# A change to a kernel

A Trainium2 kernel in raw Bass. Each change is traced through the code before it is run; then its result is given, and at the end why.

## The inputs

From the reference program:

~~~python
kernel_name = 'mk_cond_resid_d2_seqx_r8_2ae67f'
~~~

The reference program's inputs, by name, type and shape:

~~~text
x: float32 [32, 32, 128]
cond_1024: float32 [32, 128]
L0_cond_w_q: float32 [128, 128]
L0_cond_b_q: float32 [128]
L0_cond_w_k: float32 [128, 128]
L0_cond_b_k: float32 [128]
L0_cond_w_v: float32 [128, 128]
L0_cond_b_v: float32 [128]
L0_cond_w_o: float32 [128, 128]
L0_cond_b_o: float32 [128]
L0_cond_w_f1: float32 [128, 512]
L0_cond_b_f1: float32 [512]
L0_cond_w_f2: float32 [512, 128]
L0_cond_b_f2: float32 [128]
L0_cond_w_ada: float32 [128, 768]
L0_cond_b_ada: float32 [768]
L1_cond_gate_w: float32 [384, 4]
L1_cond_gate_b: float32 [4]
L1_cond_time_w: float32 [128, 8]
L1_cond_time_b: float32 [8]
L1_cond_ew1: float32 [4, 128, 512]
L1_cond_eb1: float32 [4, 512]
L1_cond_ew2: float32 [4, 512, 128]
L1_cond_eb2: float32 [4, 128]
L1_cond_sw1: float32 [128, 512]
L1_cond_sb1: float32 [512]
L1_cond_sw2: float32 [512, 128]
L1_cond_sb2: float32 [128]
~~~

## The kernel

This version passes the check below. Parts that the changes do not touch are left out, as marked.

~~~python
import math
import concourse.bass as bass
from concourse import mybir
from contextlib import ExitStack
B, S, D = 32, 32, 128
H, HD, FF = 16, 8, 512
E = 4
P = 128
TILES = B * S // P
BT = P // S
NG = 2
TG = TILES // NG
GT = TG * P
GB = B // NG
HG = 4
NHG = H // HG
FC = FF // P
VW = HG * HD + HG
SEG = 10
TAIL = S - 2 * SEG
C_ID, C_HM, C_VM, C_WM, C_TRI, C_TINY, C_END = 0, 128, 132, 136, 140, 156, 157
S_SEL, S_MT, S_END = 0, 1024, 1536
K_COND, K_BADA, K_BF1, K_EB1, K_GW, K_TW = 0, 32, 36, 40, 60, 72
K_END = 80
R_QKV, R_BO, R_BF2, R_BG, R_GB, R_TB = 0, 384, 512, 640, 896, 900
R_END = 908
def _beta(a, b):
    return math.exp(math.lgamma(a) + math.lgamma(b) - math.lgamma(a + b))
RATIO = _beta(HD / 2, 0.5) / _beta(D / 2, 0.5)
MAX_ARG = 0.9999899864196777
A = math.atanh(MAX_ARG)
TINY = 1e-30
EPS = 1e-7
def cond_resid_kernel(nc, x, consts, sels, cols, rows, w_ada, w_qkv, w_o, w_f1, w_f2, w_up, w_down, b_down, out):
    f32 = mybir.dt.float32
# ... lines 36 to 41 left out
    with ctx:
        def sb(name, shape, dt=f32):
            return ctx.enter_context(nc.sbuf_tensor(name, shape, dt))
        def sem(name):
            return ctx.enter_context(nc.semaphore(name))
        cst = sb("cst", [P, C_END])
        sel = sb("sel", [B, S_END])
        col = sb("col", [P, K_END])
        row = sb("row", [P, R_END])
        wqkv = sb("wqkv", [P, 3 * D])
        wo = sb("wo", [P, D])
        wf1 = sb("wf1", [P, FF])
        wf2 = sb("wf2", [P, FC, D])
        wdn0 = sb("wdn0", [P, FC, D])
        whi = sb("whi", [P, E + 1, FF], f32r)
        wlo = sb("wlo", [P, E + 1, FF], f32r)
# ... lines 58 to 63 stand in the diff
        silu = sb("silu", [P, B])
        mod = sb("mod", [GB, NG, 2 * E])
        xin = sb("xin", [P, TILES, D])
        x1 = sb("x1", [P, TILES, D])
        xn = sb("xn", [P, TILES, D])
        x3 = xn
        yT = sb("yT", [P, NG, GT])
        ysq = sb("ysq", [P, NG, GT])
        qkv = sb("qkv", [P, TILES, 3 * D])
        qk = sb("qk", [P, TILES, 2 * D])
        vs = sb("vs", [P, TILES, D])
        vrep = sb("vrep", [P, NG, TG * BT, D])
        qsq = [vrep[:, g].rearrange("p r d -> p (r d)")[:, 0:TG * 3 * D] for g in range(NG)]
        vexp = sb("vexp", [P, NG, TG * BT, NHG, VW])
        qT = sb("qT", [P, NG, GT])
        kexp = sb("kexp", [P, NG, TG * BT, HG, S])
        prob = sb("prob", [P, NG, NHG, GT])
        wada = prob[:, 1].rearrange("p n t -> p (n t)")[:, 0:6 * D]
        probT = sb("probT", [P, NG, NHG, GT])
        o = sb("o", [P, TILES, NHG, VW])
        osq = xn
        ain = ysq[:].rearrange("p g (t d) -> p (g t) d", d=D)
        ainT = sb("ainT", [P, NG, GT])
# ... lines 87 to 89 left out
        hsq = kexp[:].rearrange("p g r h s -> p g (r h s)").rearrange("p g (c t) -> p g c t", c=FC)
        hT = (probT, prob)
        x3hi = sb("x3hi", [P, NG, GT], f32r)
        x3lo = sb("x3lo", [P, NG, GT], f32r)
        bst = sb("bst", [P, 2, TILES, 6])
        mv = sb("mv", [P, 2, TILES, 2])
        st = sb("st", [P, 2, 24, TILES])
        heads = sb("heads", [P, NG, 4, 204])
        onrm = sb("onrm", [P, 4, TILES])
        seg = sb("seg", [P, NG, 3, GB])
        agg = sb("agg", [P, NG, 3, GB])
        gl = sb("gl", [GB, NG, 6, E])
        gp = sb("gp", [GB, NG, 2, E * E])
        gs = sb("gs", [GB, NG, 5])
# ... lines 104 to 111 stand in the diff
        hsq_ready hpair_ready hsum_ready hss_mm f_mm x3hi_ready x3lo_ready agg_ready mod_ready gate_mm
# ... lines 113 to 126 stand in the diff
        nc_v, nc_a, nc_t, nc_p = nc.vector, nc.scalar, nc.tensor, nc.gpsimd
        def T(g):
            return slice(g * TG, (g + 1) * TG)
        def tiles(g):
# ... lines 131 to 136 stand in the diff
        vslot = lambda i: vrep[:, i // 4].rearrange("p r d -> p (r d)")[:, (i % 4) * FF:(i % 4 + 1) * FF]
        wup = [vslot(i) for i in range(E + 1)]
# ... lines 139 to 145 left out
        def _(sp):
            for g in range(NG):
                sp.dma_start(xin[:, T(g), :], x[T(g)].rearrange("t p d -> p t d")).then_inc(x_in[g], 16)
            sp.dma_start(row[:], rows.broadcast_to([P, R_END])).then_inc(s["rows_in"], 16)
            sp.dma_start(wqkv[:], w_qkv).then_inc(s["wqkv_in"], 16)
            sp.dma_start(wo[:], w_o).then_inc(s["wmlp_in"], 16)
            sp.dma_start(wf1[:], w_f1).then_inc(s["wmlp_in"], 16)
            sp.dma_start(wf2[:], w_f2.rearrange("p (c d) -> p c d", c=FC)).then_inc(s["wmlp_in"], 16)
            sp.dma_start(bdn[:], b_down).then_inc(s["wmlp_in"], 16)
            def load_up(e):
                sp.dma_start(wup[e], w_up[e]).then_inc(w_in[e], 16)
# ... lines 157 to 162 stand in the diff
                sp.wait_ge(s["v_out"][g], 16)
                for h in range(HG):
                    sp.dma_start(vrep[h * S:(h + 1) * S, g, :, :].rearrange("s (t b) d -> s t b d", b=BT),
                                 v_dram[g].rearrange("(b s) t d -> s t b d", b=BT)).then_inc(vrep_in[g], 16)
            sp.wait_ge(s["vexp_ready"][0], 1)
            for e in range(E):
                load_up(e)
            sp.wait_ge(s["o_mm"][0], 1)
            for e in range(1, E + 1):
                load_down(e)
            sp.wait_ge(s["vexp_ready"][1], 1)
            load_up(E)
            for g in range(NG):
                sp.wait_ge(s["moe_acc"][g], E + 1)
                sp.dma_start(out[T(g)].rearrange("t p d -> p t d"), x3[:, T(g), :]).then_inc(s["stored"], 16)
            sp.wait_ge(s["stored"], 16 * NG)
        @block.vector
        def _(v):
            steps = [0]
            def step(ins):
                ins.then_inc(s["vec_step"], 1)
                steps[0] += 1
            def settle():
                v.wait_ge(s["vec_step"], steps[0])
            def link(ins):
                step(ins)
                settle()
# ... lines 190 to 192 left out
            def adaT_out(_):
                v.wait_ge(s["ada_mm"], 1)
                for j in range(4):
                    nc_v.tensor_scalar(adaT[:, j, :], bank[0][:, j * B:(j + 1) * B],
                                       col[:, K_BADA + j:K_BADA + j + 1], float(j % 2), ALU.add,
                                       ALU.add).then_inc(s["adaT_ready"], 1)
            def adag_out(_):
                v.wait_ge(s["rows_in"], 16)
                v.wait_ge(s["ada_mm"], 2)
                nc_v.tensor_tensor(adag[:], bank[4][0:B, 0:2 * D], row[0:B, R_BG:R_BG + 2 * D],
                                   ALU.add).then_inc(s["adag_ready"], 1)
            def silu_out(_):
                v.wait_ge(s["silu_e"], 1)
                link(nc_v.tensor_scalar(silu[:], silu[:], 1.0, None, ALU.add))
                link(nc_v.reciprocal(silu[:], silu[:]))
                nc_v.tensor_tensor(silu[:], silu[:], col[:, K_COND:K_COND + B], ALU.mult).then_inc(s["silu_ready"], 1)
            def stats(g, j, src):
                for t in tiles(g):
                    step(nc_v.bn_stats(bst[:, j, t, :], src[:, t, :]))
            def mean_square(g, j):
                q = lambda i: st[:, j, i, T(g)]
                settle()
                for t in tiles(g):
# ... lines 216 to 239 stand in the diff
                nc_v.scalar_tensor_tensor(q(13), q(12), 1e-6, mv[:, j, T(g), 1], ALU.mult,
                                          ALU.add).then_inc(s["vals"][g], 1)
            def normalise(g, j, src):
                q = lambda i: st[:, j, i, T(g)]
                v.wait_ge(s["funcs"][g], nth(FUNCS, f"rstd{j}"))
                link(nc_v.reciprocal(q(15), q(14)))
                nc_v.scalar_tensor_tensor(q(16), mv[:, j, T(g), 0], -1.0, q(15), ALU.mult,
                                          ALU.mult).then_inc(s["vals"][g], 1)
                for t in tiles(g)[::2]:
                    nc_v.tensor_scalar(xn[:, t, :], src[:, t, :], mv[:, j, t, 0:1], st[:, j, 15, t:t + 1],
                                       ALU.subtract, ALU.mult).then_inc(s["xn_even"][g], 1)
            def modulate(g, j):
                v.wait_ge(s["trans_mm"][g], nth(TRANS, f"xnT{j}"))
                v.wait_ge(s["adaT_ready"], 4)
                b0 = g * GB
                y3 = yT[:, g, :].rearrange("p (b s) -> p b s", s=S)
                sc = adaT[:, 2 * j + 1, b0:b0 + GB].unsqueeze(2).broadcast_to([P, GB, S])
                sh = adaT[:, 2 * j, b0:b0 + GB].unsqueeze(2).broadcast_to([P, GB, S])
                link(nc_v.tensor_tensor(y3, bk(g, 0)[:, :].rearrange("p (b s) -> p b s", s=S), sc, ALU.mult))
                nc_v.tensor_tensor(y3, y3, sh, ALU.add).then_inc(s["yT_ready"][g], 1)
            def clamp_y(g, j):
                q = lambda i: st[:, j, i, T(g)]
                v.wait_ge(s["funcs"][g], nth(FUNCS, f"y{j}"))
# ... lines 263 to 267 left out
            def project(g):
                v.wait_ge(s["rows_in"], 16)
                for i, t in enumerate(tiles(g)):
                    v.wait_ge(s["qkv_mm"][g], i + 1)
                    nc_v.scalar_tensor_tensor(qkv[:, t, :], bk(g, (i + 2) % 4)[:, 0:3 * D], st[:, 0, 17, t:t + 1],
                                              row[:, R_QKV:R_QKV + 3 * D], ALU.mult, ALU.add).then_inc(s["qkv_ready"][g], 1)
            def head_sums(g):
# ... lines 275 to 277 left out
                nc_v.tensor_reduce(h0[:, n_hd:n_hd + 3 * TG], h0[:, 0:n_hd].rearrange("p (w h) -> p w h", h=H),
                                   X, ALU.add).then_inc(s["vals"][g], 1)
            def head_clamps(g):
                hh = lambda i: heads[:, g, i, :]
                v.wait_ge(s["funcs"][g], nth(FUNCS, "head"))
# ... lines 283 to 286 left out
                nc_v.scalar_tensor_tensor(w3(hh(3)), w3(hh(2)), A,
                                          hh(3)[:, n_hd:n_hd + 3 * TG].unsqueeze(2).broadcast_to([P, 3 * TG, H]),
# ... lines 289 to 291 left out
                nc_v.tensor_tensor(qk[:, T(g), :].rearrange("p t (h d) -> p t h d", d=HD),
                                   qkv[:, T(g), 0:2 * D].rearrange("p t (h d) -> p t h d", d=HD),
# ... lines 294 to 306 stand in the diff
                v.wait_ge(s["o_ready"][g], 2)
                step(nc_v.reciprocal(oo(g, 0).rearrange("p (n h) -> p n h", h=HG), ov[:, :, HG * HD:VW]))
                v.wait_ge(s["osq_ready"][g], 1)
                nc_v.tensor_reduce(oo(g, 1), osq[:, T(g), :].rearrange("p t (h d) -> p (t h) d", d=HD), X,
                                   ALU.add).then_inc(s["vals"][g], 1)
            def heads_out(g):
                v.wait_ge(s["funcs"][g], nth(FUNCS, "out"))
                link(nc_v.reciprocal(oo(g, 3), oo(g, 2)))
                link(nc_v.scalar_tensor_tensor(oo(g, 3), oo(g, 3), A, oo(g, 0), ALU.mult, ALU.min))
                n = TG * NHG
                c = oo(g, 3).rearrange("p (n h) -> p n h", h=HG).unsqueeze(3).broadcast_to([P, n, HG, HD])
                nc_v.tensor_tensor(ain[:, T(g), :].rearrange("p t (n h d) -> p (t n) h d", h=HG, d=HD),
                                   o[:, T(g)].rearrange("p t n w -> p (t n) w")[:, :, 0:HG * HD]
# ... lines 320 to 322 left out
                nc_v.tensor_reduce(onrm[:, 0, T(g)], oo(g, 4).rearrange("p (t h) -> p t h", t=TG), X,
                                   ALU.add).then_inc(s["vals"][g], 1)
            def token_clamp(g):
                v.wait_ge(s["funcs"][g], nth(FUNCS, "tok"))
                link(nc_v.reciprocal(onrm[:, 2, T(g)], onrm[:, 1, T(g)]))
                link(nc_v.tensor_scalar(onrm[:, 2, T(g)], onrm[:, 2, T(g)], A, 1.0 / RATIO, ALU.mult, ALU.min))
            def branch_out(g, j, bnk, mm_done, bias, res):
                n0 = j * TG
                def project_out(t):
                    nc_v.scalar_tensor_tensor(ap[:, t, :], bk(g, bnk)[:, (t % TG) * D:(t % TG + 1) * D],
                                              onrm[:, 2, t:t + 1], row[:, bias:bias + D],
                                              ALU.mult, ALU.add).then_inc(s["ap_ready"][g], 1)
                def gained(t, i):
                    v.wait_ge(s["ap_ready"][g], n0 + i + 1)
                    nc_v.tensor_tensor(gt[:, t, :], ap[:, t, :], gain[:, t, j * D:(j + 1) * D],
                                       ALU.mult).then_inc(s["gt_ready"][g], 1)
                def dot(t, i):
                    v.wait_ge(s["gt_ready"][g], n0 + i + 1)
# ... lines 341 to 347 stand in the diff
                        project_out(t)
                    if 0 <= i - 1 < TG:
# ... lines 350 to 352 left out
                q = lambda i: st[:, j, i, T(g)]
                link(nc_v.tensor_scalar(q(0), q(1), float(D), None, ALU.mult))
                step(nc_v.tensor_scalar(q(3), q(0), -1.0, 1.0, ALU.mult, ALU.add))
            def branch_norm(g, j):
                q = lambda i: st[:, j, i, T(g)]
                v.wait_ge(s["funcs"][g], nth(FUNCS, f"a{j}"))
                step(nc_v.reciprocal(q(22), q(20)))
                step(nc_v.reciprocal(q(23), q(21)))
                settle()
                link(nc_v.tensor_scalar(q(22), q(22), A, 1.0, ALU.mult, ALU.min))
                nc_v.tensor_tensor(q(20), q(22), q(21), ALU.mult).then_inc(s["vals"][g], 1)
            def mobius(g, j, res, dst):
                q = lambda i: st[:, j, i, T(g)]
                v.wait_ge(s["funcs"][g], nth(FUNCS, f"th{j}"))
                step(nc_v.tensor_tensor(q(4), q(22), q(23), ALU.mult))
                step(nc_v.tensor_tensor(q(5), q(22), q(22), ALU.mult))
# ... lines 369 to 379 left out
                nc_v.tensor_tensor(q(3), q(3), q(8), ALU.mult).then_inc(s["vals"][g], 1)
# ... lines 381 to 411 left out
            def hidden_clamp(g):
                v.wait_ge(s["funcs"][g], nth(FUNCS, "h"))
# ... lines 414 to 434 left out
            def gate_logits(g):
                L = lambda i: gl[:, g, i, :]
                v.wait_ge(s["gate_mm"][g], nth(GATES, "logit"))
# ... lines 438 to 441 left out
                nc_v.tensor_reduce(gs[:, g, 0:1], L(0), X, ALU.max, negate=True).then_inc(s["vals"][g], 1)
            def gate_weights(g):
                L = lambda i: gl[:, g, i, :]
                v.wait_ge(s["funcs"][g], nth(FUNCS, "gexp"))
# ... lines 446 to 448 left out
                pj = L(2).unsqueeze(1).broadcast_to([GB, E, E])
                pi = L(2).unsqueeze(2).broadcast_to([GB, E, E])
                m = lambda i: gp[:, g, i, :].rearrange("p (i j) -> p i j", i=E)
                step(nc_v.tensor_tensor(m(0), pj, pi, ALU.is_gt))
                step(nc_v.tensor_tensor(m(1), pj, pi, ALU.is_equal))
                settle()
                link(nc_v.tensor_tensor(m(1), m(1), cst[0:GB, C_TRI:C_TRI + E * E].rearrange("p (i j) -> p i j", i=E),
# ... lines 456 to 458 left out
                link(nc_v.scalar_tensor_tensor(L(4), L(3), 1.5, L(2), ALU.is_lt, ALU.mult))
# ... lines 460 to 463 left out
            def token_weights(g):
                v.wait_ge(s["gate_mm"][g], nth(GATES, "token"))
                nc_v.tensor_tensor(wtok[:, :, T(g)].rearrange("p e t -> p t e"),
                                   bk(g, 3)[:, 8:8 + E * TG].rearrange("p (t e) -> p t e", e=E),
                                   cst[:, C_WM:C_WM + E].unsqueeze(1).broadcast_to([P, TG, E]),
                                   ALU.mult).then_inc(s["wtok_ready"][g], 1)
                v.wait_ge(s["gate_mm"][g], nth(GATES, "transposed"))
                v.wait_ge(s["row_ready"], NG)
                nc_v.tensor_tensor(wT[0:E, g, :], bk(g, WT_SEQ % 3)[0:E, :], sel[0:E, S_MT:S_MT + GT],
                                   ALU.mult).then_inc(s["wT_ready"][g], 1)
            def accumulate(g, e):
                v.wait_ge(s["moe_y"][g], e + 1)
                if e == 0:
# ... lines 477 to 479 left out
                if e < E:
                    for i, t in enumerate(tiles(g)):
                        last = nc_v.scalar_tensor_tensor(x3[:, t, :], bk(g, 3)[:, i * D:(i + 1) * D],
                                                         wtok[:, e, t:t + 1], x3[:, t, :], ALU.mult, ALU.add)
                else:
                    x3g = x3[:, T(g), :].rearrange("p t d -> p (t d)")
                    last = nc_v.tensor_tensor(x3g, bk(g, 3)[:, :], x3g, ALU.add)
                last.then_inc(s["moe_acc"][g], 1)
# ... lines 488 to 598 left out
            acc4(1)
        @block.scalar
# ... lines 601 to 610 stand in the diff
                act(q(8), q(3), ACT.Ln, scale=1.0, bias=1.0)
                act(q(9), q(3), ACT.Ln, scale=-1.0, bias=1.0).then_inc(s["funcs"][g], 1)
            def rstd(g, j):
                q = lambda i: st[:, j, i, T(g)]
                a.wait_ge(s["vals"][g], nth(VALS, f"var{j}"))
                act(q(14), q(13), ACT.Sqrt).then_inc(s["funcs"][g], 1)
            def normalise(g, j, src):
                a.wait_ge(s["vals"][g], nth(VALS, f"nb{j}"))
                for t in tiles(g)[1::2]:
                    act(xn[:, t, :], src[:, t, :], ACT.Identity, scale=st[:, j, 15, t:t + 1],
                        bias=st[:, j, 16, t:t + 1]).then_inc(s["xn_odd"][g], 1)
            def square_y(g, j):
                a.wait_ge(s["yT_ready"][g], j + 1)
                act(ysq[:, g, :], yT[:, g, :], ACT.Square).then_inc(s["ysq_ready"][g], 1)
# ... lines 625 to 636 stand in the diff
                    act(qsq[g][:, i * 3 * D:(i + 1) * 3 * D], qkv[:, t, :], ACT.Square).then_inc(s["qsq_ready"][g], 1)
            def head_norms(g):
                a.wait_ge(s["vals"][g], nth(VALS, "head"))
                act(heads[:, g, 1, :], heads[:, g, 0, :], ACT.Sqrt, bias=tiny).then_inc(s["funcs"][g], 1)
            def copy_qT(g):
# ... lines 642 to 655 stand in the diff
                for i in range(2):
                    t = g * TG + 2 * i
                    act(o[:, t:t + 2].rearrange("p t n w -> p (t n w)"), bk(g, i)[:, 0:2 * NHG * VW],
                        ACT.Copy).then_inc(s["o_ready"][g], 1)
                a.wait_ge(s["o_ready"][g], 2)
                act(osq[:, T(g), :].rearrange("p t (n w) -> p (t n) w", w=HG * HD),
                    o[:, T(g)].rearrange("p t n w -> p (t n) w")[:, :, 0:HG * HD], ACT.Square).then_inc(s["osq_ready"][g], 1)
            def out_norms(g):
                a.wait_ge(s["vals"][g], nth(VALS, "out"))
                act(oo(g, 2), oo(g, 1), ACT.Sqrt, bias=tiny).then_inc(s["funcs"][g], 1)
            def copy_ainT(g):
                a.wait_ge(s["trans_mm"][g], nth(TRANS, "ainT"))
                act(ainT[:, g, :], bk(g, 2)[:, :], ACT.Copy).then_inc(s["ainT_ready"][g], 1)
            def token_norms(g):
                a.wait_ge(s["vals"][g], nth(VALS, "tok"))
                act(onrm[:, 1, T(g)], onrm[:, 0, T(g)], ACT.Sqrt, bias=tiny).then_inc(s["funcs"][g], 1)
            def branch_squares(g, j):
                n0 = j * TG
                def square(i, src, ready, lane, q):
                    t = g * TG + i
                    a.wait_ge(s[ready][g], n0 + i + 1)
                    act(qk[:, t, lane * D:(lane + 1) * D], src[:, t, :], ACT.Square,
                        accum_out=st[:, j, q, t:t + 1]).then_inc(s["sq_done"][g], 1)
# ... lines 679 to 684 left out
                act(st[:, j, 20:22, T(g)], st[:, j, 20:22, T(g)], ACT.Sqrt, bias=tiny).then_inc(s["funcs"][g], 1)
            def tanh_norm(g, j):
                a.wait_ge(s["vals"][g], nth(VALS, f"n{j}"))
                act(st[:, j, 22, T(g)], st[:, j, 20, T(g)], ACT.Tanh).then_inc(s["funcs"][g], 1)
            def branch_scaled(g, j):
                a.wait_ge(s["vals"][g], nth(VALS, f"beta{j}"))
                for t in tiles(g) if j == 0 else tiles(g)[1::2]:
                    act(tmp[:, t, :], gt[:, t, :], ACT.Copy, scale=st[:, j, 3, t:t + 1]).then_inc(s["xtmp_mid"][g], 1)
            def copy_rsb(g):
                a.wait_ge(s["rsb_mm"][g], 1)
                act(rsb[:, g, :], bk(g, 2)[:, :], ACT.Copy).then_inc(s["rsb_ready"][g], 1)
# ... lines 696 to 699 left out
            def hidden_norms(g):
                a.wait_ge(s["hss_mm"][g], 1)
                act(onrm[:, 3, T(g)], bk(g, 1)[:, 0:TG], ACT.Sqrt, bias=tiny).then_inc(s["funcs"][g], 1)
            def x3_high(g):
                a.wait_ge(s["trans_mm"][g], nth(TRANS, "x3T"))
                act(x3hi[:, g, :], bk(g, 3)[:, :], ACT.Copy).then_inc(s["x3hi_ready"][g], 1)
            def gate_exp(g):
                a.wait_ge(s["vals"][g], nth(VALS, "logit"))
                act(gl[:, g, 1, :], gl[:, g, 0, :], ACT.Exp, bias=gs[:, g, 0:1]).then_inc(s["funcs"][g], 1)
            def gelu(g, e):
                if e >= 2:
                    a.wait_ge(s["moe_y"][g], e - 1)
                for c in range(FC):
# ... lines 713 to 719 stand in the diff
            def square_y0(g): square_y(g, 0)
            def norm_y0(g): norm_y(g, 0)
# ... lines 722 to 728 stand in the diff
            def square_y1(g): square_y(g, 1)
            def norm_y1(g): norm_y(g, 1)
# ... lines 731 to 738 left out
            a.dma_start(cst[:], consts).then_inc(s["consts_in"], 16)
            a.dma_start(col[:], cols).then_inc(s["consts_in"], 16)
# ... lines 741 to 748 stand in the diff
            rstd0(1)
            normalise0(0)
            normalise0(1)
            square_y0(0)
# ... lines 753 to 760 stand in the diff
            head_norms(1)
            copy_qT(0)
# ... lines 763 to 777 left out
            branch_squares0(1)
            tanh_norm0(0)
# ... lines 780 to 787 stand in the diff
            rstd1(1)
            normalise1(0)
# ... lines 790 to 820 left out
        @block.gpsimd
        def _(p):
# ... lines 823 to 828 stand in the diff
                    nc_p.tensor_copy(vd[:, :, HG * HD:VW], vm.unsqueeze(1).broadcast_to([P, n, HG]))
# ... lines 830 to 835 stand in the diff
                nc_p.tensor_tensor(vs[:, T(g), :].rearrange("p t (h d) -> p t h d", d=HD),
                                   qkv[:, T(g), 2 * D:3 * D].rearrange("p t (h d) -> p t h d", d=HD),
                                   c.unsqueeze(3).broadcast_to([P, TG, H, HD]), ALU.mult).then_inc(s["v_ready"][g], 1)
            def expand_v(g):
                vd = vexp[:, g].rearrange("p r n w -> p (r n) w")
                p.wait_ge(vrep_in[g], 16 * HG)
                nc_p.tensor_tensor(vd[:, :, 0:HG * HD].rearrange("p n (h d) -> p n h d", d=HD),
                                   vrep[:, g].rearrange("p r (n h d) -> p (r n) h d", h=HG, d=HD),
                                   vm.unsqueeze(1).broadcast_to([P, n, HG]).unsqueeze(3).broadcast_to([P, n, HG, HD]),
                                   ALU.mult).then_inc(s["vexp_ready"][g], 1)
# ... lines 846 to 852 stand in the diff
                nc_p.tensor_tensor(hsq[:, g, 0, :], hsq[:, g, 0, :], hsq[:, g, 1, :], ALU.add).then_inc(s["hpair_ready"][g], 1)
            def add_x(g):
                for i, t in enumerate(tiles(g)[1::2]):
# ... lines 856 to 861 stand in the diff
            expand_v(1)
            ones_row(0)
            ones_row(1)
            split_up(0)
            split_up(1)
# ... lines 867 to 872 stand in the diff
            add_x(1)
        @block.tensor
        def _(pe):
            mm, tr = nc_t.matmul, nc_t.transpose
            def ada(_):
                cond = col[:, K_COND:K_COND + B]
                pe.wait_ge(s["consts_in"], 32)
                pe.wait_ge(s["wada_in"], 16)
                for j, c in enumerate((0, 1, 3, 4)):
                    last = mm(bank[0][:, j * B:(j + 1) * B], wada[:, c * D:(c + 1) * D], cond, start=True, stop=True)
                last.then_inc(s["ada_mm"], 1)
# ... lines 884 to 897 stand in the diff
                last.then_inc(s["trans_mm"][g], 1)
            def norm_rows(g, j):
                pe.wait_ge(s["ones_ready"], 1)
                pe.wait_ge(s["ysq_ready"][g], j + 1)
                if j == 1:
                    pe.wait_ge(s["silu_ready"], 1)
                    mm(bk(g, 1)[0:GB, 8:8 + 2 * E], silu[:, g * GB:(g + 1) * GB], col[:, K_TW:K_TW + 2 * E],
                       start=True, stop=True)
                for i in range(TG):
                    last = mm(bk(g, 1)[:, i:i + 1], ysq[:, g, i * P:(i + 1) * P], ones[:], start=True, stop=True)
                last.then_inc(s["yss_mm"][g], 1)
            def xn_transposed(g, j):
                pe.wait_ge(s["xn_even"][g], (j + 1) * TG // 2)
                pe.wait_ge(s["xn_odd"][g], (j + 1) * TG // 2)
                if j == 0:
                    if g == 0:
                        pe.wait_ge(s["adaT_ready"], 4)
                    else:
                        pe.wait_ge(s["adag_ready"], 1)
# ... lines 917 to 923 stand in the diff
                       start=True, stop=True).then_inc(s["qkv_mm"][g], 1)
            def transpose_qk(g):
                pe.wait_ge(s["qk_ready"][g], 1)
                for half in range(2):
# ... lines 928 to 944 stand in the diff
            def weigh_v(g):
                pe.wait_ge(s["pT_even"][g], 2)
                pe.wait_ge(s["pT_odd"][g], 2)
                pe.wait_ge(s["vexp_ready"][g], 1)
                for t in range(TG):
                    for n in range(NHG):
                        c = ((t % 2) * NHG + n) * VW
                        for b in range(BT):
                            last = mm(bk(g, t // 2)[b * S:(b + 1) * S, c:c + VW],
                                      probT[:, g, n, t * P + b * S:t * P + (b + 1) * S],
                                      vexp[:, g, t * BT + b, n, :], start=True, stop=True)
                last.then_inc(s["o_mm"][g], 1)
# ... lines 957 to 959 left out
            def project_out(g):
                pe.wait_ge(s["wmlp_in"], 64)
                pe.wait_ge(s["ainT_ready"][g], 1)
                for t in range(TG):
                    last = mm(bk(g, 3)[:, t * D:(t + 1) * D], ainT[:, g, t * P:(t + 1) * P], wo[:], start=True, stop=True)
                last.then_inc(s["ap_mm"][g], 1)
            def hidden(g):
                pe.wait_ge(s["yT_ready"][g], 2)
                for i, c in enumerate(UPB):
                    if i == 2:
                        pe.wait_ge(s["rs_ready"][g], 1)
                        for t in range(TG):
                            tt = g * TG + t
                            last = mm(bk(g, 2)[:, t * P:(t + 1) * P], st[:, 1, 18, tt:tt + 1].broadcast_to([P, P]), ident,
                                      start=True, stop=True)
                        last.then_inc(s["rsb_mm"][g], 1)
# ... lines 976 to 978 left out
                    mm(bk(g, c)[:, :], wf1[:, i * P:(i + 1) * P], yT[:, g, :], start=True, stop=True) \
                        .then_inc(s["up_mm"][g], 1)
            def hidden_norms(g):
                pe.wait_ge(s["hsum_ready"][g], 1)
                for t in range(TG):
                    last = mm(bk(g, 1)[:, t:t + 1], hsq[:, g, 0, t * P:(t + 1) * P], ones[:], start=True, stop=True)
                last.then_inc(s["hss_mm"][g], 1)
            def mlp_out(g):
                pe.wait_ge(s["hf_ready"][g], FC)
                for t in range(TG):
                    for c in range(FC):
                        last = mm(bk(g, 0)[:, t * D:(t + 1) * D], hf[:, g, c, t * P:(t + 1) * P], wf2[:, c, :],
                                  start=c == 0, stop=c == FC - 1)
                last.then_inc(s["f_mm"][g], 1)
# ... lines 993 to 995 left out
            def gate(g):
                pe.wait_ge(s["agg_ready"][g], 1)
                for j in range(3):
                    last = mm(bk(g, 3)[0:GB, 0:E], agg[:, g, j, :], col[:, K_GW + j * E:K_GW + (j + 1) * E],
                              start=j == 0, stop=j == 2)
                last.then_inc(s["gate_mm"][g], 1)
            def token_weights(g):
                pe.wait_ge(s["w_ready"][g], 1)
                for t in range(TG):
                    last = mm(bk(g, 3)[:, 8 + E * t:8 + E * (t + 1)], sel[0:GB, S_SEL + t * P:S_SEL + (t + 1) * P],
                              gl[:, g, 5, :], start=True, stop=True)
                last.then_inc(s["gate_mm"][g], 1)
                bank_read(g, WT_SEQ)
                mm(bk(g, WT_SEQ % 3)[0:E, :], gl[:, g, 5, :], sel[0:GB, S_SEL:S_SEL + GT],
# ... lines 1010 to 1016 left out
            def up(g, e):
                pe.wait_ge(s["x3lo_ready"][g], 1)
                pe.wait_ge(s["split"], e + 1)
                lo, hi, xlo, xhi = wlo[:, e, :], whi[:, e, :], x3lo[:, g, :], x3hi[:, g, :]
                for c in range(FC):
# ... lines 1022 to 1024 left out
                    mm(z, hi[:, c * P:(c + 1) * P], xhi, start=True, stop=False)
                    mm(z, lo[:, c * P:(c + 1) * P], xhi, start=False, stop=False)
                    mm(z, hi[:, c * P:(c + 1) * P], xlo, start=False, stop=True).then_inc(s["moe_up"][g], 1)
            def down(g, e):
# ... lines 1029 to 1036 left out
                for t in range(TG):
                    d = bk(g, 3)[:, t * D:(t + 1) * D]
                    if e == E:
                        mm(d, wT[:, g, t * P:(t + 1) * P], bdn[:], start=True, stop=False)
                    for c in range(FC):
                        last = mm(d, hT[e % 2][:, g, c, t * P:(t + 1) * P], wdn[e][:, c, :],
                                  start=c == 0 and e < E, stop=c == FC - 1)
                last.then_inc(s["moe_y"][g], 1)
# ... lines 1045 to 1053 left out
            def down0(g): down(g, 0)
            def down1(g): down(g, 1)
            def down2(g): down(g, 2)
# ... lines 1057 to 1064 stand in the diff
            norm_rows0(1)
            project(0)
            project(1)
# ... lines 1068 to 1115 left out
_OUT = (B, S, D)
def _constants(np):
    c = np.zeros((P, C_END), np.float32)
    i = np.arange(P)
    c[:, C_ID:C_ID + P] = np.eye(P)
    c[:, C_HM:C_HM + HG] = (i[:, None] // HD) % HG == np.arange(HG)
    c[:, C_VM:C_VM + HG] = i[:, None] // S == np.arange(HG)
    keep = np.ones((S, E))
    keep[SEG:2 * SEG, 1] = 0
    keep[0:SEG, 2] = 0
    c[:, C_WM:C_WM + E] = np.tile(keep, (BT, 1))
    c[:, C_TRI:C_TRI + E * E] = np.tril(np.ones((E, E)), -1).reshape(1, -1)
    c[:, C_TINY] = TINY
    m = np.zeros((B, S_END), np.float32)
    m[:, S_SEL:S_SEL + B * S] = np.arange(B * S)[None, :] // S == np.arange(B)[:, None]
    m[0:E, S_MT:S_MT + GT] = np.tile(keep, (GB, 1)).T
    return c, m
def kernel(**inputs):
    import numpy as np
    import concourse.bacc as bacc
    from concourse.bass_utils import run_bass_kernel_spmd
    a = {k: np.asarray(v) for k, v in inputs.items()}
    L0 = lambda n: a["L0_cond_" + n]
    L1 = lambda n: a["L1_cond_" + n]
    chunks = lambda w: np.ascontiguousarray(w.reshape(FC, P, D).transpose(1, 0, 2).reshape(P, FC * D))
    bada = L0("b_ada").reshape(6, D)
    eb1 = np.concatenate([L1("eb1"), L1("sb1")[None]]).reshape((E + 1) * FC, P)
    consts, sels = _constants(np)
    arrays = {
        "x": a["x"].reshape(TILES, P, D),
        "consts": consts,
        "sels": sels,
        "cols": np.concatenate([a["cond_1024"].T, bada[[0, 1, 3, 4]].T, L0("b_f1").reshape(FC, P).T, eb1.T,
                                L1("gate_w").reshape(3, D, E).transpose(1, 0, 2).reshape(D, 3 * E), L1("time_w")], axis=1),
        "rows": np.concatenate([L0("b_q"), L0("b_k"), L0("b_v"), L0("b_o"), L0("b_f2"), bada[2], bada[5],
                                L1("gate_b"), L1("time_b")])[None],
        "w_ada": L0("w_ada"),
        "w_qkv": np.concatenate([L0("w_q"), L0("w_k"), L0("w_v")], axis=1),
# ... lines 1154 to 1162 left out
    for name in arrays:
        arrays[name] = np.ascontiguousarray(arrays[name])
        aps.append(nc.dram_tensor(name, arrays[name].shape, mybir.dt.from_np(arrays[name].dtype),
                                  kind="ExternalInput").ap())
# ... lines 1167 to 1170 left out
~~~

## The check

Each version is built for the chip and then run in the instruction-level simulator with its race detector on. The run must end, and the outputs must be finite and agree with the reference within bounds. A version can fail by a data race, a semaphore race, a deadlock, NaN or inf, wrong values, a read of memory that it has not written, or a refusal by the build. The simulator fills memory that was never written with NaN and refuses most reads of bytes that still belong to an earlier tile.

## Change 1, to the kernel above

~~~diff
--- before.py
+++ after.py
@@ -58,6 +58,7 @@
         bdn = sb("bdn", [E + 1, D])
         ident = cst[:, C_ID:C_ID + P]
         ones = sb("ones", [P, 1])
+        half = sb("half", [P, 1])
         adaT = sb("adaT", [P, 4, B])
         adag = sb("adag", [B, 2 * D])
         gain = sb("gain", [P, TILES, 2 * D])
@@ -104,8 +105,9 @@
         wtok = sb("wtok", [P, E, TILES])
         wT = qT[0:E + 1]
         bank = [ctx.enter_context(nc.psum_tensor(f"bank{i}", [P, 512], f32)) for i in range(8)]
+        gain_dram = nc.dram_tensor("gain_dram", (B, 2 * D), f32, kind="Internal").ap()
         v_dram = nc.dram_tensor("v_dram", (NG, P, TG, D), f32, kind="Internal").ap()
-        both = """trans_mm xn_even xn_odd vals funcs yT_ready ysq_ready yss_mm
+        both = """trans_mm xn_even xn_odd vals funcs rms_ready yT_ready ysq_ready yss_mm
         qkv_mm qkv_ready qsq_ready c_ready v_ready vexp_ready qk_ready qT_ready kexp_ready sc_mm p_ready
         pT_mm pT_even pT_odd o_mm o_ready osq_ready ain_ready ainT_ready ap_mm ap_ready gt_ready sq_done
         xtmp_mid xtmp_even xtmp_odd x1_ready x3_ready rs_ready rsb_mm rsb_ready up_mm hf_ready
@@ -113,14 +115,14 @@
         w_ready wtok_ready wT_ready moe_up moe_h moe_y moe_acc v_out""".split()
         s = {n: [sem(f"{n}{g}") for g in range(NG)] for n in both}
         once = """consts_in wada_in sels_in rows_in wqkv_in wmlp_in ones_ready ada_mm adaT_ready adag_ready
-        gain_mm gain_ready silu_e silu_ready split stored vec_step pool_step row_ready""".split()
+        gain_out gain_in silu_e silu_ready split stored vec_step pool_step row_ready""".split()
         s.update({n: sem(n) for n in once})
         x_in = [sem(f"x_in{g}") for g in range(NG)]
         vrep_in = [sem(f"vrep_in{g}") for g in range(NG)]
         w_in = [sem(f"w_in{e}") for e in range(E + 1)]
         TRANS = "xnT0 qT kT ainT xnT1 x3T".split()
         VALS = "mean0 m0 var0 nb0 head out tok n0 beta0 mean1 m1 var1 nb1 n1 beta1 logit".split()
-        FUNCS = "src0 ln0 rstd0 y0 head out tok a0 th0 src1 ln1 rstd1 y1 h a1 th1 gexp".split()
+        FUNCS = "ln0 rstd0 y0 head out tok a0 th0 ln1 rstd1 y1 h a1 th1 gexp".split()
         GATES = "logit token transposed".split()
         def nth(names, name):
             return names.index(name) + 1
@@ -131,6 +133,7 @@
             return range(g * TG, (g + 1) * TG)
         def bk(g, i):
             return bank[4 * g + i]
+        BANKS = [0, 2, 3, 1]
         UPB = [3, 0, 2, 1]
         def oo(g, i):
             return heads[:, g].rearrange("p i w -> p (i w)")[:, i * TG * H:(i + 1) * TG * H]
@@ -157,6 +160,13 @@
             def load_down(e):
                 sp.dma_start(wdn[e], w_down[e].rearrange("p (c d) -> p c d", c=FC)).then_inc(w_in[e], 16)
             load_down(0)
+            sp.wait_ge(s["adag_ready"], 1)
+            sp.dma_start(gain_dram, adag[:]).then_inc(s["gain_out"], 16)
+            sp.wait_ge(s["gain_out"], 16)
+            for b in range(BT):
+                sp.dma_start(gain[b * S:(b + 1) * S, :, :],
+                             gain_dram.rearrange("(t b) d -> b t d", b=BT)[b:b + 1].broadcast_to([S, TILES, 2 * D])) \
+                    .then_inc(s["gain_in"], 16)
             for g in range(NG):
                 sp.wait_ge(s["v_ready"][g], 1)
                 sp.dma_start(v_dram[g], vs[:, T(g), :]).then_inc(s["v_out"][g], 16)
@@ -216,24 +226,24 @@
                     step(nc_v.bn_aggr(mv[:, j, t, :], bst[:, j, t, :]))
                 settle()
                 link(nc_v.tensor_tensor(q(0), mv[:, j, T(g), 0], mv[:, j, T(g), 0], ALU.mult))
-                nc_v.tensor_tensor(q(1), q(0), mv[:, j, T(g), 1], ALU.add).then_inc(s["vals"][g], 1)
+                nc_v.scalar_tensor_tensor(q(1), q(0), TINY, mv[:, j, T(g), 1], ALU.add, ALU.add) \
+                    .then_inc(s["vals"][g], 1)
             def log_small(g, j):
                 q = lambda i: st[:, j, i, T(g)]
-                v.wait_ge(s["funcs"][g], nth(FUNCS, f"src{j}"))
-                nc_v.tensor_scalar(q(3), q(2), MAX_ARG, None, ALU.min).then_inc(s["vals"][g], 1)
+                v.wait_ge(s["rms_ready"][g], j + 1)
+                nc_v.tensor_scalar(q(3), q(2), D ** 0.5, MAX_ARG, ALU.mult, ALU.min).then_inc(s["vals"][g], 1)
                 link(nc_v.reciprocal(q(4), q(2)))
                 v.wait_ge(s["vals"][g], nth(VALS, f"m{j}"))
                 link(nc_v.tensor_tensor(q(5), q(3), q(3), ALU.mult))
-                link(nc_v.tensor_scalar(q(6), q(5), 1.0 / 13, None, ALU.mult))
-                for i in (11, 9, 7, 5, 3):
-                    link(nc_v.scalar_tensor_tensor(q(6), q(6), 1.0 / i, q(5), ALU.add, ALU.mult))
+                link(nc_v.tensor_scalar(q(6), q(5), 1.0 / 5, 1.0 / 3, ALU.mult, ALU.add))
+                link(nc_v.tensor_tensor(q(6), q(6), q(5), ALU.mult))
                 step(nc_v.tensor_scalar(q(6), q(6), 1.0, None, ALU.add))
-                step(nc_v.tensor_scalar(q(7), q(3), 0.25, None, ALU.is_lt))
+                step(nc_v.tensor_scalar(q(7), q(3), 0.05, None, ALU.is_lt))
             def log_factor(g, j):
                 q = lambda i: st[:, j, i, T(g)]
                 v.wait_ge(s["funcs"][g], nth(FUNCS, f"ln{j}"))
                 link(nc_v.tensor_tensor(q(10), q(8), q(9), ALU.subtract))
-                link(nc_v.scalar_tensor_tensor(q(11), q(10), 0.5, q(4), ALU.mult, ALU.mult))
+                link(nc_v.scalar_tensor_tensor(q(11), q(10), 0.5 * D ** -0.5, q(4), ALU.mult, ALU.mult))
                 link(nc_v.copy_predicated(q(11), q(7).bitcast(u32), q(6)))
                 link(nc_v.reciprocal(q(12), q(11)))
                 link(nc_v.tensor_tensor(q(12), q(12), q(12), ALU.mult))
@@ -294,13 +304,15 @@
                                    c4.unsqueeze(3).broadcast_to([P, TG, 2 * H, HD]), ALU.mult).then_inc(s["qk_ready"][g], 1)
             def expand_k(g):
                 v.wait_ge(s["trans_mm"][g], nth(TRANS, "kT"))
-                n = TG * BT
-                kk = bk(g, 1)[:, :].rearrange("p (r s) -> p r s", s=S).unsqueeze(2).broadcast_to([P, n, HG, S])
-                hm = cst[:, C_HM:C_HM + HG].unsqueeze(1).broadcast_to([P, n, HG]).unsqueeze(3).broadcast_to([P, n, HG, S])
-                nc_v.tensor_tensor(kexp[:, g], kk, hm, ALU.mult).then_inc(s["kexp_ready"][g], 1)
+                hm = cst[:, C_HM:C_HM + HG].unsqueeze(1).broadcast_to([P, BT, HG]).unsqueeze(3).broadcast_to([P, BT, HG, S])
+                for i in range(TG):
+                    kk = bk(g, 1)[:, i * P:(i + 1) * P].rearrange("p (r s) -> p r s", s=S).unsqueeze(2) \
+                        .broadcast_to([P, BT, HG, S])
+                    nc_v.tensor_tensor(kexp[:, g, i * BT:(i + 1) * BT], kk, hm, ALU.mult).then_inc(s["kexp_ready"][g], 1)
             def copy_probs(g):
-                for i in (0, 2):
-                    v.wait_ge(s["pT_mm"][g], i + 1)
+                for k in (0, 2):
+                    i = BANKS[k]
+                    v.wait_ge(s["pT_mm"][g], k + 1)
                     nc_v.tensor_copy(probT[:, g, i, :], bk(g, i)[:, :]).then_inc(s["pT_even"][g], 1)
             def head_squares(g):
                 ov = o[:, T(g)].rearrange("p t n w -> p (t n) w")
@@ -341,7 +353,7 @@
                     step(nc_v.tensor_tensor_reduce(out=tmp[:, t, :], in0=res[:, t, :], in1=gt[:, t, :], scale=1.0,
                                                    scalar=0.0, op0=ALU.mult, op1=ALU.add, accum_out=st[:, j, 19, t:t + 1]))
                 v.wait_ge(s[mm_done][g], 1)
-                v.wait_ge(s["gain_ready"], 2 * (g + 1))
+                v.wait_ge(s["gain_in"], 16 * BT)
                 for i in range(TG + 2):
                     t = g * TG + i
                     if i < TG:
@@ -601,10 +613,6 @@
         def _(a):
             act = nc_a.activation
             tiny = cst[:, C_TINY:C_TINY + 1]
-            def src_norm(g, j):
-                q = lambda i: st[:, j, i, T(g)]
-                a.wait_ge(s["vals"][g], nth(VALS, f"mean{j}"))
-                act(q(2), q(1), ACT.Sqrt, scale=float(D), bias=tiny).then_inc(s["funcs"][g], 1)
             def logs(g, j):
                 q = lambda i: st[:, j, i, T(g)]
                 a.wait_ge(s["vals"][g], nth(VALS, f"m{j}"))
@@ -625,12 +633,6 @@
             def norm_y(g, j):
                 a.wait_ge(s["yss_mm"][g], j + 1)
                 act(st[:, j, 0, T(g)], bk(g, 1)[:, 0:TG], ACT.Sqrt, bias=tiny).then_inc(s["funcs"][g], 1)
-            def gains(g):
-                for i in range(2):
-                    a.wait_ge(s["gain_mm"], 2 * g + i + 1)
-                    t = g * TG + 2 * i
-                    act(gain[:, t:t + 2, :].rearrange("p t d -> p (t d)"), bk(g, 2 + i)[:, :],
-                        ACT.Copy).then_inc(s["gain_ready"], 1)
             def square_qkv(g):
                 for i, t in enumerate(tiles(g)):
                     a.wait_ge(s["qkv_ready"][g], i + 1)
@@ -642,14 +644,15 @@
                 a.wait_ge(s["trans_mm"][g], nth(TRANS, "qT"))
                 act(qT[:, g, :], bk(g, 0)[:, :], ACT.Copy).then_inc(s["qT_ready"][g], 1)
             def exps(g):
-                a.wait_ge(s["sc_mm"][g], 1)
-                for i in range(NHG):
+                for k, i in enumerate(BANKS):
+                    a.wait_ge(s["sc_mm"][g], 1 if k < 3 else 2)
                     act(prob[:, g, i, :], bk(g, i)[:, :], ACT.Exp, scale=HD ** -0.5).then_inc(s["p_ready"][g], 1)
             def silu_exp(_):
                 act(silu[:], col[:, K_COND:K_COND + B], ACT.Exp, scale=-1.0).then_inc(s["silu_e"], 1)
             def copy_probs(g):
-                for i in (1, 3):
-                    a.wait_ge(s["pT_mm"][g], i + 1)
+                for k in (1, 3):
+                    i = BANKS[k]
+                    a.wait_ge(s["pT_mm"][g], k + 1)
                     act(probT[:, g, i, :], bk(g, i)[:, :], ACT.Copy).then_inc(s["pT_odd"][g], 1)
             def copy_o(g):
                 a.wait_ge(s["o_mm"][g], 1)
@@ -713,7 +716,6 @@
                     a.wait_ge(s["moe_up"][g], e * FC + c + 1)
                     act(hT[e % 2][:, g, c, :], bk(g, chunk_seq(e, c) % 3)[:, :], ACT.Gelu_apprx_tanh,
                         bias=col[:, K_EB1 + e * FC + c:K_EB1 + e * FC + c + 1]).then_inc(s["moe_h"][g], 1)
-            def src_norm0(g): src_norm(g, 0)
             def logs0(g): logs(g, 0)
             def rstd0(g): rstd(g, 0)
             def normalise0(g): normalise(g, 0, xin)
@@ -722,7 +724,6 @@
             def branch_squares0(g): branch_squares(g, 0)
             def tanh_norm0(g): tanh_norm(g, 0)
             def branch_scaled0(g): branch_scaled(g, 0)
-            def src_norm1(g): src_norm(g, 1)
             def logs1(g): logs(g, 1)
             def rstd1(g): rstd(g, 1)
             def normalise1(g): normalise(g, 1, x1)
@@ -741,8 +742,6 @@
             a.dma_start(wada, w_ada).then_inc(s["wada_in"], 16)
             a.dma_start(sel[:], sels).then_inc(s["sels_in"], 16)
             a.wait_ge(s["consts_in"], 32)
-            src_norm0(0)
-            src_norm0(1)
             logs0(0)
             logs0(1)
             rstd0(0)
@@ -753,8 +752,6 @@
             square_y0(1)
             norm_y0(0)
             norm_y0(1)
-            gains(0)
-            gains(1)
             square_qkv(0)
             square_qkv(1)
             head_norms(0)
@@ -780,8 +777,6 @@
             tanh_norm0(1)
             branch_scaled0(0)
             branch_scaled0(1)
-            src_norm1(0)
-            src_norm1(1)
             logs1(0)
             logs1(1)
             rstd1(0)
@@ -823,6 +818,8 @@
             vm = cst[:, C_VM:C_VM + HG]
             n = TG * BT * NHG
             def start(_):
+                nc_p.memset(half[:], 0.5).then_inc(s["pool_step"], 1)
+                p.wait_ge(s["pool_step"], 1)
                 p.wait_ge(s["consts_in"], 32)
                 for g in range(NG):
                     vd = vexp[:, g].rearrange("p r n w -> p (r n) w")
@@ -830,6 +827,12 @@
             def ones_row(g):
                 p.wait_ge(s["sc_mm"][g], 1)
                 nc_p.memset(wT[:, g, :], 1.0).then_inc(s["row_ready"], 1)
+            def root_mean_square(g, j):
+                p.wait_ge(s["vals"][g], nth(VALS, f"mean{j}"))
+                nc_p.tensor_tensor(st[:, j, 2, T(g)], st[:, j, 1, T(g)], half[:].broadcast_to([P, TG]), ALU.pow) \
+                    .then_inc(s["rms_ready"][g], 1)
+            def rms0(g): root_mean_square(g, 0)
+            def rms1(g): root_mean_square(g, 1)
             def clamp_v(g):
                 p.wait_ge(s["c_ready"][g], 1)
                 c = heads[:, g, 3, 0:TG * 3 * H].rearrange("p (t h) -> p t h", t=TG)[:, :, 2 * H:3 * H]
@@ -846,7 +849,7 @@
             def split_up(e):
                 p.wait_ge(w_in[e], 32)
                 nc_p.tensor_copy(whi[:, e, :], wup[e]).then_inc(s["pool_step"], 1)
-                p.wait_ge(s["pool_step"], e + 1)
+                p.wait_ge(s["pool_step"], e + 2)
                 nc_p.tensor_tensor(wlo[:, e, :], wup[e], whi[:, e, :].bitcast(f32), ALU.subtract).then_inc(s["split"], 1)
             def pair_squares(g):
                 p.wait_ge(s["hsq_ready"][g], 2)
@@ -856,6 +859,8 @@
                     p.wait_ge(s["xtmp_mid"][g], TG + i + 1)
                     nc_p.tensor_tensor(tmp[:, t, :], tmp[:, t, :], xin[:, t, :], ALU.add).then_inc(s["xtmp_odd"][g], 1)
             start(0)
+            rms0(0)
+            rms0(1)
             clamp_v(0)
             clamp_v(1)
             expand_v(0)
@@ -867,6 +872,8 @@
             split_up(2)
             split_up(3)
             split_up(4)
+            rms1(0)
+            rms1(1)
             pair_squares(0)
             pair_squares(1)
             add_x(0)
@@ -884,14 +891,6 @@
                 for i, c in enumerate((2, 5)):
                     last = mm(bank[4][0:B, i * D:(i + 1) * D], cond, wada[:, c * D:(c + 1) * D], start=True, stop=True)
                 last.then_inc(s["ada_mm"], 1)
-            def gains(g):
-                pe.wait_ge(s["adag_ready"], 1)
-                pe.wait_ge(s["sels_in"], 16)
-                for i, t in enumerate(tiles(g)):
-                    last = mm(bk(g, 2 + i // 2)[:, i % 2 * 2 * D:(i % 2 + 1) * 2 * D],
-                              sel[:, S_SEL + t * P:S_SEL + (t + 1) * P], adag[:], start=True, stop=True)
-                    if i % 2:
-                        last.then_inc(s["gain_mm"], 1)
             def transpose_group(dst, src, g):
                 for i, t in enumerate(tiles(g)):
                     last = tr(dst[:, i * P:(i + 1) * P], src[:, t, :], ident)
@@ -917,7 +916,6 @@
                 transpose_group(bk(g, 0), xn, g)
             def project(g):
                 pe.wait_ge(s["wqkv_in"], 16)
-                pe.wait_ge(s["gain_ready"], 2 * (g + 1))
                 pe.wait_ge(s["funcs"][g], nth(FUNCS, "y0"))
                 for t in range(TG):
                     mm(bk(g, (t + 2) % 4)[:, 0:3 * D], yT[:, g, t * P:(t + 1) * P], wqkv[:],
@@ -928,17 +926,20 @@
                     transpose_group(bk(g, half), qk[:, :, half * D:(half + 1) * D], g)
             def scores(g):
                 pe.wait_ge(s["qT_ready"][g], 1)
-                pe.wait_ge(s["kexp_ready"][g], 1)
-                for r in range(TG * BT):
-                    t, b = divmod(r, BT)
-                    for n in range(NHG):
-                        last = mm(bk(g, n)[b * S:(b + 1) * S, t * P:(t + 1) * P],
-                                  qT[n * 32:(n + 1) * 32, g, r * S:(r + 1) * S],
-                                  kexp[n * 32:(n + 1) * 32, g, r].rearrange("p h s -> p (h s)"), start=True, stop=True)
-                last.then_inc(s["sc_mm"][g], 1)
+                for heads4 in (BANKS[:3], BANKS[3:]):
+                    for t in range(TG):
+                        pe.wait_ge(s["kexp_ready"][g], t + 1 if len(heads4) > 1 else TG)
+                        for n in heads4:
+                            for b in range(BT):
+                                r = t * BT + b
+                                last = mm(bk(g, n)[b * S:(b + 1) * S, t * P:(t + 1) * P],
+                                          qT[n * 32:(n + 1) * 32, g, r * S:(r + 1) * S],
+                                          kexp[n * 32:(n + 1) * 32, g, r].rearrange("p h s -> p (h s)"),
+                                          start=True, stop=True)
+                    last.then_inc(s["sc_mm"][g], 1)
             def transpose_probs(g):
-                for n in range(NHG):
-                    pe.wait_ge(s["p_ready"][g], n + 1)
+                for k, n in enumerate(BANKS):
+                    pe.wait_ge(s["p_ready"][g], k + 1)
                     for t in range(TG):
                         last = tr(bk(g, n)[:, t * P:(t + 1) * P], prob[:, g, n, t * P:(t + 1) * P], ident)
                     last.then_inc(s["pT_mm"][g], 1)
@@ -1057,8 +1058,6 @@
             def down3(g): down(g, 3)
             def down4(g): down(g, 4)
             ada(0)
-            gains(0)
-            gains(1)
             xn_transposed0(0)
             xn_transposed0(1)
             norm_rows0(0)
~~~

### Trace

1. Hunks in order.
- `half` [P,1] is added.
- `gain_dram` is added, plus semaphores `rms_ready`, `gain_out` and `gain_in`. `gain_mm`, `gain_ready` and the `src` entries of `FUNCS` go. `BANKS = [0, 2, 3, 1]` is new.
- SP stores `adag` to DRAM and broadcasts it back into `gain`.
- `mean_square` adds TINY. `log_small` and `log_factor` take a root mean square and a shorter series.
- `expand_k` becomes four instructions. `copy_probs`, `exps`, `scores` and `transpose_probs` follow `BANKS`.
- `branch_out` waits on `gain_in`.
- ACT loses `src_norm` and `gains`.
- Pool gains a memset, `root_mean_square` and `pool_step` at `e + 2`.
- PE loses `gains` with its waits, and `project` loses its `gain_ready` wait.

2. `half` and pow. Pool issues `memset(half[:], 0.5).then_inc(pool_step, 1)`, then waits for 1, so the later `half[:].broadcast_to([P, TG])` reads written bytes. All operands of `root_mean_square` are SBUF [P,4] fp32. The Trainium skill's GPSIMD page only forbids PSUM there; it does not say whether pow is taken, and the positive base `q(1) >= 1e-30` gives a finite root.

3. `pool_step`. The memset makes 1 and `split_up(0)`'s copy makes 2 = `e + 2`; `split_up(2)` makes 4; `split_up(4)` makes 6. Every printed count agrees.

4. Arithmetic. rms = sqrt(mean² + var). `q(3) = min(rms * D**0.5, MAX_ARG)` is the clamped norm. `q(11) = (ln - ln) * 0.5 * D**-0.5 / rms` is atanh(n)/n with n = rms·sqrt(D). The series gives (x²/5 + 1/3)·x² + 1, whose dropped term at x = 0.05 is x⁶/7, about 2e-9. The logs take over above 0.05, with relative cancellation near 1e-6. Does another reader still expect `q(2)` to be the norm? Some branch lines are left out; the printed readers of slots 0 to 3 use `q(1)` and `q(3)`. No error in value shows.

5. `funcs` counts. ACT now begins each group with `logs0`, and `nth(FUNCS, "ln0")` = 1, `rstd0` = 2, `y0` = 3. All waits go through `nth`, so removing two entries shifts both sides alike. `vals` still carries mean0 = 1 and m0 = 2, both from the Vector engine. Pool waits for 1, and `log_small` waits for `rms_ready` at `j + 1`.

6. Pool order: can `rms1` after `split_up(4)` hang? `split_up(4)` needs `w_in[4]` = 32, from `load_down(4)` (behind `o_mm[0]`) and `load_up(4)` (behind `vexp_ready[1]`, incremented by Pool's earlier `expand_v(1)`). Neither needs layer 1 statistics. `pair_squares` and `add_x` come later. No cycle shows.

7. Gain path. SP waits for `adag_ready`, whose producer needs `rows_in` (issued earlier by SP) and `ada_mm` = 2. The store is waited to `gain_out` = 16 before the reads. For b = 2, partitions 64 to 95 and tile t receive batch row 4t + 2. The old `sel` product gave (128t + p)//32, the same. Each of the four loads adds 16, and the wait is for 16·4 = 64, the total, so no partial count can satisfy it. The slice [1,8,256] broadcast to [32,8,256] matches its destination.

8. `expand_k` and `scores`. For i = 0 the output is `kexp[:, g, 0:4]` of shape [P,4,4,32]; for i = 3 it is rows 12 to 15. PE takes heads 0, 2, 3 for t = 0 at `kexp_ready` = 1, at t = 3 at 4. While the Vector engine still reads bank 1 (the kT transposes), PE writes banks 0, 2, 3 only. Bank 1 is written in the second pass at `kexp_ready` = TG = 4, after the last read. Bank 0 is guarded by `qT_ready`. Each head keeps its row tile in its own bank, so two row tiles never share one.

9. Early `sc_mm`. ACT reads banks 0, 2, 3 at `sc_mm` = 1 while PE writes bank 1, and reads bank 1 at 2. `ones_row` also fires at 1: it writes `wT = qT[0:E + 1]`, partitions 0 to 4. Is head 1 still reading `qT`? It reads `qT[32:64]`, disjoint. Head 0, on partitions 0 to 31, was in the first pass, and matmuls complete in program order by the Trainium skill's TensorE page. Closed.

10. Probabilities. The Vector engine copies k = 0, 2 (banks 0, 3) at `pT_mm` = 1, 3. ACT copies k = 1, 3 (banks 2, 1) at 2, 4. Transposes wait for `p_ready` = k + 1 in the same order. `weigh_v` reuses banks 0 and 1 only after `pT_even` = 2 and `pT_odd` = 2.

11. Waits removed with the blocks. ACT's `gains` took `gain_mm`; `project`'s `gain_ready` guarded the gain banks 2 and 3, which nothing now fills beforehand. PE's `gains` took `adag_ready` (bank 4 keeps it in `xn_transposed`) and `pe.wait_ge(s["sels_in"], 16)`. Who now orders the load of `sel`?

12. The load remains: `a.dma_start(sel[:], sels).then_inc(s["sels_in"], 16)`. PE's `token_weights` waits only `w_ready` before it reads `sel[0:GB, S_SEL + t * P:...]` for t = 0 to 3, and it reads `sel` again as the moving operand of the `wT` matmul. The Vector `token_weights` waits `gate_mm` and `row_ready`, then reads `sel[0:E, S_MT:S_MT + GT]`. No printed line waits on `sels_in` any longer.

13. Does another wait cover it? `consts_in` = 32 counts the `cst` and `col` loads, and `wada_in` counts `wada`; both precede `sel` on the ACT queue. The Trainium skill's DMA page says that even two DMAs through one engine or queue are not ordered, and that the completion semaphore is the ordering. So reaching `w_ready` through a long chain of other work proves nothing about `sel`, however late it comes. Left-out Vector lines in `gate_weights` and elsewhere could hold such a wait; none printed does, and their neighbours do not touch `sel`.

14. Weighing. The bank reorder, the DRAM round trip, the counts and the mathematics close. What stays open is the read of `sel`, unordered with its DMA on every schedule once the removed PE wait is gone. In time the bytes would have landed, so values would be right; the race detector is what objects. The forecast is a data race on `sel` at PE's `token_weights`, with residual doubt only for the left-out lines.

Verdict before the run: it fails with a data race (chance of passing: 24 in 100).

### Result

The version failed with a data race.

~~~text
RaceCondition: Single-core race (core 0)
READ(sel) without proper synchronization with prior op WRITE(sel) that updates sels_in to 16, but this READ only waited on sels_in >= 0. The prior op is SDMA packets on HWDGE queue of Activation (qActDynamicHW) engines 0,1,2,3,4,5,6,7,8,9,10,11,12,13,14,15 (#3 on engine 0).
Prior Instruction I-896 : ACT DMACopy out=[dt.float32@sel_set:[[1536, 32], [1, 1536]]] in=[dt.float32@sels_set:[[1536, 32], [1, 1536]]] queue=qActDynamicHW mode=Copy oob_is_err=True cce_op=AluOpType.bypass single_packet=False ant_dge_precooked=True  update:S[sels_in]+=16
Current Instruction I-1879 :  PE Matmult wait:S[w_ready0]>=1 out=[dt.float32@bank3_set+8:[[512, 128], [1, 4]]] in=[dt.float32@gl_set+20:[[48, 16], [1, 4]], dt.float32@sel_set:[[1536, 16], [1, 128]]] start_tensor_calc=True stop_tensor_calc=True tile_size=(32, 128) tile_position=(0, 0) 
~~~

## Trying a fix

Steps 11 to 13 found it: I-896 is ACT's load of `sel`, I-1879 PE's `token_weights` matmul, which waits `w_ready0` >= 1 but has `sels_in` >= 0. That reader needs the deleted wait for 16; Vector's read then follows through `gate_mm`.

~~~diff
--- before.py
+++ after.py
@@ -1002,4 +1002,5 @@
                 last.then_inc(s["gate_mm"][g], 1)
             def token_weights(g):
+                pe.wait_ge(s["sels_in"], 16)
                 pe.wait_ge(s["w_ready"][g], 1)
                 for t in range(TG):
~~~

One DMA raises `sels_in` to its full 16, so PE's wait orders the landed bytes before both uses of `sel`. Vector waits for the `transposed` count of `gate_mm`, raised after that wait, and so inherits the order. The load depends on no PE work, so no cycle arises. The residual risk is a later fault that the first race hid, in `wT`, the split or left-out lines. Chance of passing: 88 in 100.

The patched version passed the check.

The pass confirms that the wait on `sels_in` closes the race; the patched version was not run on a chip. It cures the fault and gives up no part of the change. The increment of `gate_mm` for `transposed`, which the forecast names, is in a left-out line, but Vector's order does not rest on it: Vector first waits for the `token` count, and the printed line that raises it comes after PE's wait on `sels_in`. Another place would be a PE wait before the first `token_weights` call.

## Why change 1 failed

The rule comes from the Trainium skill's DMA page: only the full completion count shows that data has landed, and sharing a queue with `cst`, `col` and `wada` does not make their completion counts show that `sel` has landed.

In the kernel before the change, the wait in `gains` stood earlier on PE's queue, so it covered the later PE reads.

On a chip the read is equally unordered, but it comes after a long chain of other work. Whether stale bytes would ever be read was not run.

The trace in hindsight. The forecast was right, and by the real cause. Steps 11 to 13 decided it, and they hold.

Step 4's list of readers is too short: printed lines in `mean_square` and `branch_out` also read `q(0)`, and `log_small` itself reads `q(2)`, now as the root mean square. None of them expects the norm there, so the step's conclusion stands. Recounted: 16·4 = 64 for `gain_in`, `e + 2` for `pool_step`, (0.05)⁶/7 = 2.2e-9, batch row 4t + 2.

Step 13's doubt about left-out lines is settled for PE: the checker found no wait that covered its read. The pass of the patched version also settles, for the simulator, the pow, the bank order and the `gain_dram` path, which the repair leaves unchanged.

To carry over. When a block is deleted, list every semaphore wait inside it and check whether later reads or writes on that engine, or on engines it signals, relied on that wait to be ordered after a DMA or an instruction that remains.
